# A change to a kernel

A Trainium2 kernel in Tile for eight cores. Each change is traced through the code before it is run; then its result is given, and at the end why.

## The inputs

From the reference program:

~~~python
kernel_name = 'mk_macaron_d1_jaxref_r8_677331'
~~~

The reference program's inputs, by name, type and shape, before any split over the cores:

~~~text
L0_attn_x: bfloat16 [4, 512, 256]
L0_attn_w_qkv: bfloat16 [768, 256]
L0_attn_b_qkv: bfloat16 [768]
L0_attn_w_out: bfloat16 [256, 256]
L0_attn_b_out: bfloat16 [256]
L0_ffn_Wr: bfloat16 [256, 12]
L0_ffn_br: bfloat16 [12]
L0_ffn_w1: bfloat16 [12, 256, 640]
L0_ffn_b1: bfloat16 [12, 640]
L0_ffn_w2: bfloat16 [12, 640, 256]
L0_ffn_b2: bfloat16 [12, 256]
L0_ffn_Wp1: bfloat16 [256, 128]
L0_ffn_bp1: bfloat16 [128]
L0_ffn_Wp2: bfloat16 [128, 1]
L0_ffn_bp2: bfloat16 [1]
~~~

## The kernel

This version passes the check below.

~~~python
import math
from contextlib import ExitStack
import ml_dtypes
import numpy as np
import concourse.bass as bass
import concourse.tile as tile
from concourse import mybir
from concourse.replica_groups import CoreAddress, get_dma_mask_from_physical, logical_to_physical_core_id
F32 = mybir.dt.float32
BF = mybir.dt.bfloat16
F16 = mybir.dt.float16
I32 = mybir.dt.int32
ACT = mybir.ActivationFunctionType
ALU = mybir.AluOpType
AX = mybir.AxisListType
ENG = mybir.EngineType
E, I, D, H = 12, 640, 256, 16
NI = I // 128
NB = 6
GROUPS = [list(range(8))]
def input_shard_spec():
    return {"L0_attn_x": (("core_a", "core_b"), "hbm", None)}
def _tables():
    bf = ml_dtypes.bfloat16
    start = 2.0 ** (-2.0 ** (-(math.log2(H) - 3)))
    slopes = np.array([start ** (i + 1) for i in range(H)], dtype=np.float32)
    lam = np.exp(-slopes.astype(np.float64))
    pos = np.arange(128)
    diff = pos[None, :] - pos[:, None]
    causal = np.where(diff >= 0, lam[:, None, None] ** np.maximum(diff, 0), 0.0)
    mask = np.zeros((128, 4, 4, 128))
    qdec = np.zeros((128, 2, 256))
    ldec = np.zeros((128, 2))
    for h in range(H):
        m, j, r = h // 8, (h % 8) // 2, h % 2
        mask[:, j, 2 * m + r, :] = causal[h]
        p0 = 16 * (h % 8)
        qdec[p0 : p0 + 16, m, :] = lam[h] ** (np.arange(256) + 1.0)[None, :]
        ldec[p0 : p0 + 16, m] = lam[h] ** 128
    kdec = lam[None, :] ** (127.0 - pos[:, None])
    diag = np.kron(np.eye(8), np.ones((16, 1)))
    par = np.stack([(pos // 16) % 2 == 0, (pos // 16) % 2 == 1], 1)
    slot = pos[:, None] + 128.0 * np.arange(NB)[None, :]
    return {
        "f32": np.concatenate([np.eye(128), slot, kdec, ldec, diag, par], 1).astype(np.float32),
        "b16": np.concatenate([np.eye(128), diff > 0, np.tile(np.arange(256.0) + 1, (128, 1)), pos[:, None] + 1, pos[:, None] + 129], 1).astype(bf),
        "row": np.tile(np.arange(768.0), (128, 1)).astype(np.float16),
        "mask": mask.reshape(128, 2048).astype(bf),
        "qdec": qdec.reshape(128, 512).astype(bf),
        "half": np.stack([np.full((128, 1), float(r % 2)) for r in range(8)]).astype(np.float32),
    }
def kernel(tc, ins, outs):
    nc = tc.nc
    out = outs[0]
    es = ExitStack()
    const = es.enter_context(tc.sbuf_pool(name="const", bufs=1))
    work = es.enter_context(tc.sbuf_pool(name="work", bufs=2))
    hpool = es.enter_context(tc.sbuf_pool(name="hp", bufs=3))
    psum = es.enter_context(tc.psum_pool(name="psum", bufs=1))
    banks = [psum.tile([128, 512], F32, name=f"bank{i}") for i in range(8)]
    turn = [0]
    def ps():
        turn[0] = (turn[0] + 1) % 8
        return banks[turn[0]]
    tabs = {k: nc.inline_tensor(v, name="tab_" + k) for k, v in _tables().items()}
    nc.scalar.preload_act_table_set("natural_log_exp_and_others")
    es.enter_context(tc.manual_schedule(engines={ENG.PE, ENG.Activation, ENG.DVE, ENG.SP}))
    xin = const.tile([128, 2, D], BF, name="xin")
    nc.sync.dma_start(out=xin[:], in_=ins["L0_attn_x"][0].rearrange("(t p) d -> p t d", p=128))
    tf = const.tile([128, 162], F32, name="tf")
    nc.sync.dma_start(out=tf[:], in_=tabs["f32"][:, :])
    ident, slot, kdec, ldec, diag, par = tf[:, 0:128], tf[:, 128:134], tf[:, 134:150], tf[:, 150:152], tf[:, 152:160], tf[:, 160:162]
    tb = const.tile([128, 514], BF, name="tb")
    nc.scalar.dma_start(out=tb[:], in_=tabs["b16"][:, :])
    identb, tri, iota, tok = tb[:, 0:128], tb[:, 128:256], tb[:, 256:512], tb[:, 512:514]
    wr = const.tile([128, 2, E], BF, name="wr")
    nc.scalar.dma_start(out=wr[:], in_=ins["L0_ffn_Wr"][:, :].rearrange("(k p) e -> p k e", p=128))
    brt = const.tile([128, E], BF, name="brt")
    nc.gpsimd.dma_start(out=brt[:], in_=ins["L0_ffn_br"][:].partition_broadcast(128))
    bpad = const.tile([128, I + D], BF, name="bpad")
    nc.vector.memset(bpad[:], 0.0)
    nc.scalar.dma_start(out=bpad[0:E, 0:I], in_=ins["L0_ffn_b1"][:, :])
    nc.scalar.dma_start(out=bpad[0:E, I:], in_=ins["L0_ffn_b2"][:, :])
    rows = const.tile([128, 768], F16, name="rows")
    brow = const.tile([128, 1024], BF, name="brow")
    esel = const.tile([128, E, 256], BF, name="esel")
    for e in range(E):
        nc.gpsimd.tensor_copy(esel[:, e, :], ident[:, e : e + 1].to_broadcast([128, 256]))
    nc.gpsimd.memset(brow[:], 0.0)
    w1, w2 = [], []
    for e in range(E):
        a = const.tile([128, 2, I], BF, name=f"w1_{e}")
        b = const.tile([128, NI, D], BF, name=f"w2_{e}")
        nc.sync.dma_start(out=a[:], in_=ins["L0_ffn_w1"][e].rearrange("(k p) i -> p k i", p=128))
        nc.sync.dma_start(out=b[:], in_=ins["L0_ffn_w2"][e].rearrange("(k p) d -> p k d", p=128))
        if e == 0:
            nc.sync.dma_start(out=rows[:], in_=tabs["row"][:, :])
        w1.append(a)
        w2.append(b)
    wp1 = const.tile([128, 2, 128], BF, name="wp1")
    nc.sync.dma_start(out=wp1[:], in_=ins["L0_ffn_Wp1"][:, :].rearrange("(k p) f -> p k f", p=128))
    pb = const.tile([128, 3], BF, name="pb")
    nc.sync.dma_start(out=pb[:, 0:1], in_=ins["L0_ffn_bp1"][:].rearrange("(p o) -> p o", o=1))
    nc.sync.dma_start(out=pb[:, 1:2], in_=ins["L0_ffn_Wp2"][:, :])
    nc.sync.dma_start(out=pb[:, 2:3], in_=ins["L0_ffn_bp2"][:].partition_broadcast(128))
    wqkv = const.tile([128, 6, D], BF, name="wqkv")
    nc.sync.dma_start(out=wqkv[:], in_=ins["L0_attn_w_qkv"][:, :].rearrange("(k p) d -> p k d", p=128))
    wo = const.tile([128, 2, D], BF, name="wo")
    nc.sync.dma_start(out=wo[:], in_=ins["L0_attn_w_out"][:, :].rearrange("(k p) d -> p k d", p=128))
    nc.sync.dma_start(out=brow[0:1, 0:768], in_=ins["L0_attn_b_qkv"][:].rearrange("(o f) -> o f", o=1))
    nc.sync.dma_start(out=brow[0:1, 768:1024], in_=ins["L0_attn_b_out"][:].rearrange("(o f) -> o f", o=1))
    qdec = const.tile([128, 2, 256], BF, name="qdec")
    nc.sync.dma_start(out=qdec[:], in_=tabs["qdec"][:, :].rearrange("p (a b) -> p a b", a=2))
    mask = const.tile([128, 4, 512], BF, name="mask")
    nc.sync.dma_start(out=mask[:], in_=tabs["mask"][:, :].rearrange("p (a b) -> p a b", a=4))
    pid = nc.gpsimd.partition_id()
    half = const.tile([128, 1], F32, name="half")
    nc.gpsimd.dma_start(out=half[:], in_=tabs["half"][bass.ds(pid, 1), :, :].rearrange("o p f -> p (o f)"))
    pidv = nc.vector.partition_id()
    base = (pidv // 2) * 2
    basep = (nc.tensor.partition_id() // 2) * 2
    full = const.tile([128, 8, 2 * D], BF, name="full")
    nc.gpsimd.memset(full[:], 0.0)
    onesb = const.tile([128, 128], BF, name="onesb")
    nc.vector.memset(onesb[:], 1.0)
    epsb = const.tile([128, 1], F32, name="epsb")
    nc.vector.memset(epsb[:], 1e-5)
    for b in (6, 7):
        nc.vector.memset(banks[b][:], 0.0)
    def xchg(dst, src):
        with tc.collective(replica_groups=GROUPS, shared_outs=[dst[:]], sems=1) as cc:
            inc = cc.remote_dma_broadcast_einops(dst[:], src, remote_sem=cc.sems[0], repeat="R p f -> S p R f")
            cc.wait_inc(cc.sems[0], inc, acquire=[dst[:]])
    def stats(xt, produce=None, second=None):
        st = work.tile([128, 2, 6], F32, name="lnst")
        mv = work.tile([128, 2, 2], F32, name="lnmv")
        for t in range(2):
            if produce:
                produce(t)
            nc.vector.bn_stats(st[:, t, :], xt[:, t, :])
        for t in range(2):
            nc.vector.bn_aggr(mv[:, t, :], st[:, t, :])
        rstd = work.tile([128, 2], F32, name="rstd")
        nc.scalar.activation(rstd[:], mv[:, :, 1], ACT.Ln, bias=epsb[:])
        nc.scalar.activation(rstd[:], rstd[:], ACT.Exp, scale=-0.5)
        if second:
            second()
        nm = work.tile([128, 2], F32, name="nm")
        nc.vector.scalar_tensor_tensor(nm[:], mv[:, :, 0], -1.0, rstd[:], ALU.mult, ALU.mult)
        return mv, rstd, nm
    def normalize(xt, mv, rstd, nm, split, name="xn"):
        xn = work.tile([128, 2, D], BF, name=name)
        for t in range(2):
            if split and t == 0:
                nc.vector.tensor_scalar(xn[:, t, :], xt[:, t, :], mv[:, t, 0:1], rstd[:, t : t + 1], ALU.subtract, ALU.mult)
            else:
                nc.scalar.activation(xn[:, t, :], xt[:, t, :], ACT.Identity, bias=nm[:, t : t + 1], scale=rstd[:, t : t + 1])
        return xn
    pw = ps()
    for k in range(2):
        nc.tensor.matmul(pw[:, 0:E], onesb[:], wr[:, k, :], start=k == 0, stop=k == 1)
    wsum = const.tile([128, E], F32, name="wsum")
    nc.vector.tensor_copy(wsum[:], pw[:, 0:E])
    def warm(n, bank):
        for _ in range(n):
            nc.tensor.matmul(banks[bank][:], onesb[:], esel[:, 0:2, :].rearrange("p a c -> p (a c)"), start=True, stop=True)
    def ffn(xt, exact, name, during, after, st):
        parts = [work.tile([128, 2, D], BF, name="xhi")]
        if not exact:
            parts.append(work.tile([128, 2, D], BF, name="xlo"))
        hs = []
        for t in range(2):
            bank = ps()
            pt = bank[:].bitcast(BF) if exact else bank[:]
            for k in range(2):
                nc.tensor.transpose(pt[:, k * 128 : k * 128 + 128], xt[:, t, k * 128 : k * 128 + 128], identb if exact else ident)
            src = pt[:, 0:256].rearrange("p (k c) -> p k c", k=2)
            nc.scalar.copy(parts[0][:, :, t * 128 : t * 128 + 128], src)
            hs.append(src)
        mv, rstd, nm = st()
        if exact:
            br = const.tile([128, E], F32, name="br")
            nc.vector.tensor_copy(br[:], brt[:])
            gp["br"] = br
        xn = normalize(xt, mv, rstd, nm, False)
        if not exact:
            for t in range(2):
                c = slice(t * 128, t * 128 + 128)
                nc.vector.tensor_tensor(parts[1][:, :, c], hs[t], parts[0][:, :, c], ALU.subtract)
        shift = work.tile([128, 2, E], F32, name="shift")
        for t in range(2):
            nc.vector.scalar_tensor_tensor(shift[:, t, :], wsum[:], nm[:, t : t + 1], gp["br"][:], ALU.mult, ALU.add)
        pl = ps()
        for t in range(2):
            n = 0
            for part in parts:
                for k in range(2):
                    nc.tensor.matmul(pl[:, t * E : t * E + E], part[:, k, t * 128 : t * 128 + 128], wr[:, k, :],
                                     start=n == 0, stop=n == 2 * len(parts) - 1)
                    n += 1
        warm(2, 7)
        lg = work.tile([128, 2, E], F32, name="lg")
        mx = work.tile([128, 2, 8], F32, name="mx")
        mk = work.tile([128, 2, E], BF, name="mk")
        for t in range(2):
            nc.vector.scalar_tensor_tensor(lg[:, t, :], pl[:, t * E : t * E + E], rstd[:, t : t + 1], shift[:, t, :], ALU.mult, ALU.add)
        for t in range(2):
            nc.vector.max(mx[:, t, :], lg[:, t, :])
        nc.vector.tensor_tensor(mk[:], lg[:], mx[:, :, 2:3].to_broadcast([128, 2, E]), ALU.is_ge)
        pr = banks[6]
        nc.tensor.matmul(pr[:, 24:36], onesb[:], mk[:, 0, :], start=True, stop=False)
        nc.tensor.matmul(pr[:, 24:36], onesb[:], mk[:, 1, :], start=False, stop=True)
        nc.tensor.matmul(pr[:, 0:12], tri, mk[:, 0, :], start=True, stop=True)
        nc.tensor.matmul(pr[:, 12:24], tri, mk[:, 1, :], start=True, stop=False)
        nc.tensor.matmul(pr[:, 12:24], onesb[:], mk[:, 0, :], start=False, stop=True)
        warm(1, 7)
        iv = work.tile([128, 2 * E], I32, name="iv")
        nc.vector.tensor_scalar(iv[0:1, 0:E], pr[0:1, 24:36], 1.0, None, ALU.max)
        pos1 = work.tile([128, 2, E], F32, name="pos1")
        rank = pr[:, 0:24].rearrange("p (t e) -> p t e", t=2)
        nc.vector.scalar_tensor_tensor(pos1[:], rank, 1.0, mk[:], ALU.add, ALU.mult)
        def w(ap, eng, e, two=False):
            return ap.shape_from_register(eng.shape_register(e + (E if two else 0)))
        Yt = const.tile([128, 2, 1024], BF, name="Yt")
        S, X, h = {}, {}, {}
        def onehot(e):
            S[e] = hpool.tile([128, 2, 256], BF, name="S")
            for t in range(2):
                o, i = (S[e][:, t, :], iota) if e < 2 else (w(S[e][:, t, :], nc.vector, e), w(iota, nc.vector, e))
                nc.vector.tensor_scalar(o, i, pos1[:, t, e : e + 1], None, ALU.is_equal)
        def gather(e):
            g = banks[5]
            for k in range(2):
                for t in range(2):
                    nc.tensor.matmul(w(g[:, k * 256 : k * 256 + 256], nc.tensor, e), xn[:, t, k * 128 : k * 128 + 128],
                                     w(S[e][:, t, :], nc.tensor, e), start=t == 0, stop=t == 1)
            X[e] = hpool.tile([128, 2, 256], BF, name="X")
            nc.vector.tensor_copy(w(X[e][:], nc.vector, e, True), w(g[:].rearrange("p (k c) -> p k c", k=2), nc.vector, e, True))
        def up(e):
            h[e] = hpool.tile([128, NI, 256], BF, name="h")
            for i in range(NI):
                bank = banks[4] if i == 4 else banks[e % 2 + 2 * (i // 2)]
                c = (e % 2 if i == 4 else i % 2) * 256
                o = w(bank[:, c : c + 256], nc.tensor, e)
                for k in range(2):
                    nc.tensor.matmul(o, w1[e][:, k, i * 128 : i * 128 + 128], w(X[e][:, k, :], nc.tensor, e), start=k == 0, stop=False)
                nc.tensor.matmul(o, bpad[:, i * 128 : i * 128 + 128], w(esel[:, e, :], nc.tensor, e), start=False, stop=True)
                if i == 1:
                    nc.scalar.activation(w(h[e][:, 0:2, :], nc.scalar, e, True),
                                         w(bank[:].rearrange("p (k c) -> p k c", k=2), nc.scalar, e, True), ACT.Relu)
                elif i == 3:
                    nc.vector.tensor_scalar(w(h[e][:, 2:4, :], nc.vector, e, True),
                                            w(bank[:].rearrange("p (k c) -> p k c", k=2), nc.vector, e, True), 0.0, None, ALU.max)
                elif i == 4:
                    nc.scalar.activation(w(h[e][:, 4, :], nc.scalar, e), w(bank[:, c : c + 256], nc.scalar, e), ACT.Relu)
        def down(e):
            y = banks[6 + e % 2]
            for k in range(2):
                if e == E - 1:
                    y = banks[7 - k]
                o = w(y[:, k * 256 : k * 256 + 256], nc.tensor, e)
                for i in range(NI):
                    nc.tensor.matmul(o, w2[e][:, i, k * 128 : k * 128 + 128], w(h[e][:, i, :], nc.tensor, e), start=i == 0, stop=False)
                nc.tensor.matmul(o, bpad[:, I + k * 128 : I + k * 128 + 128], w(esel[:, e, :], nc.tensor, e), start=False, stop=True)
            if e == E - 1:
                flip(2)
                flip(3)
                for k in range(2):
                    nc.scalar.copy(Yt[:, k, bass.ds(offr[e], 256)], banks[7 - k][:, k * 256 : k * 256 + 256])
                return
            nc.scalar.copy(Yt[:, :, bass.ds(offr[e], 256)], y[:].rearrange("p (k c) -> p k c", k=2))
        why = "counts of a 0/1 mask over the 256 tokens of the core, clamped to 1..256"
        why2 = "exclusive prefix sums of counts that add up to 768"
        def shapes(eng, et, both):
            _, cnt = nc.values_load_multi_w_load_instructions(iv[0:1, 0:E], engines=[et], min_val=1, max_val=256,
                                                              skip_runtime_bounds_check_because=why)
            one, two, row = eng.to_reg(1), eng.to_reg(2), eng.to_reg(256)
            for g0 in range(0, E, 4):
                eng.move_shape([eng.shape_register(e) for e in range(g0, g0 + 4)],
                               [[(one, cnt[e]), (one, one), (one, one), (one, one)] for e in range(g0, g0 + 4)])
                if both:
                    eng.move_shape([eng.shape_register(E + e) for e in range(g0, g0 + 4)],
                                   [[(one, cnt[e]), (row, two), (one, one), (one, one)] for e in range(g0, g0 + 4)])
        onehot(0)
        onehot(1)
        shapes(nc.tensor, ENG.PE, False)
        shapes(nc.vector, ENG.DVE, True)
        shapes(nc.scalar, ENG.Activation, True)
        gather(0)
        off = work.tile([128, 16 + E], F32, name="off")
        tmp = work.tile([128, 16 + E], F32, name="offb")
        nc.vector.memset(off[:, 0:17], 0.0)
        nc.vector.memset(tmp[:, 0:16], 0.0)
        nc.vector.tensor_copy(off[:, 17 : 16 + E], pr[:, 24:35])
        src, dst = off, tmp
        for sh in (1, 2, 4, 8):
            nc.vector.tensor_tensor(dst[:, 16:], src[:, 16:], src[:, 16 - sh : 16 + E - sh], ALU.add)
            src, dst = dst, src
        offs = src[:, 16:]
        nc.vector.tensor_copy(iv[0:1, E:], offs[0:1, :])
        _, offr = nc.values_load_multi_w_load_instructions(iv[0:1, E:], engines=[ENG.Activation], min_val=0, max_val=768,
                                                           skip_runtime_bounds_check_because=why2)
        up(0)
        mine = work.tile([128, 2 * E], F32, name="mine")
        nc.vector.tensor_copy(mine[:, E:], pr[:, 24:36])
        ex = work.tile([128, 2, E], F32, name="ex")
        nc.vector.tensor_tensor(ex[:], lg[:], mx[:, :, 0:1].to_broadcast([128, 2, E]), ALU.subtract)
        nc.scalar.activation(ex[:], ex[:], ACT.Exp)
        gather(1)
        onehot(2)
        z = work.tile([128, 2, 1], F32, name="z")
        nc.vector.reduce_sum(z[:], ex[:], axis=AX.X)
        nc.vector.reciprocal(z[:], z[:])
        q = work.tile([128, 2, E], F32, name="q")
        nc.vector.scalar_tensor_tensor(q[:], ex[:], 1.0, z[:].to_broadcast([128, 2, E]), ALU.subtract, ALU.mult)
        nc.scalar.activation(q[:], q[:], ACT.Exp)
        up(1)
        gather(2)
        onehot(3)
        nc.vector.tensor_tensor(q[:], q[:], mk[:], ALU.mult)
        s = work.tile([128, 2, 1], F32, name="s")
        nc.vector.reduce_sum(s[:], q[:], axis=AX.X)
        nc.vector.reciprocal(s[:], s[:])
        nc.vector.tensor_tensor(q[:], q[:], s[:].to_broadcast([128, 2, E]), ALU.mult)
        ehl = work.tile([128, 2, 2, E], BF, name="ehl")
        nc.vector.tensor_copy(ehl[:, 0], q[:])
        nc.vector.tensor_tensor(ehl[:, 1], q[:], ehl[:, 0], ALU.subtract)
        down(0)
        up(2)
        gather(3)
        onehot(4)
        pe = banks[6]
        for n in range(4):
            nc.tensor.matmul(pe[:, 0:E], onesb[:], ehl[:, n // 2, n % 2, :], start=n == 0, stop=n == 3)
        nc.vector.tensor_copy(mine[:, 0:E], pe[:, 0:E])
        down(1)
        every = const.tile([128, 8, 2 * E], F32, name="every_" + name)
        xchg(every, mine[:])
        after()
        pm1 = work.tile([128, 2, E], F32, name="pm1")
        nc.vector.tensor_tensor(pm1[:], offs.rearrange("p (o e) -> p o e", o=1).to_broadcast([128, 2, E]), mk[:], ALU.mult)
        nc.vector.tensor_tensor(pm1[:], pm1[:], pos1[:], ALU.add)
        top = work.tile([128, 2, 8], F32, name="top")
        for t in range(2):
            nc.vector.max(top[:, t, :], pm1[:, t, :])
        nc.vector.tensor_scalar(top[:, :, 0:3], top[:, :, 0:3], 1.0, None, ALU.subtract)
        ST = const.tile([128, NB, 256], BF, name="ST")
        hots = {}
        def hot(n):
            t, k = n // 3, n % 3
            hots[n] = const.tile([128, 768], BF, name=f"hot{n}")
            nc.vector.tensor_scalar(hots[n][:], rows[:], top[:, t, k : k + 1], None, ALU.is_equal)
        rt = work.tile([128, NB], F32, name="rt")
        def rowtok():
            pt = banks[5]
            for b in range(NB):
                for n in range(6):
                    nc.tensor.matmul(pt[:, b : b + 1], hots[n][:, b * 128 : b * 128 + 128], tok[:, n // 3 : n // 3 + 1],
                                     start=n == 0, stop=n == 5)
            nc.vector.tensor_copy(rt[:], pt[:, 0:NB])
        def scatter_cols(b):
            nc.vector.tensor_scalar(ST[:, b, :], iota, rt[:, b : b + 1], None, ALU.is_equal)
        ws = work.tile([128, NB], F32, name="ws")
        def rowweights():
            tot = work.tile([128, 2 * E], F32, name="tot")
            nc.vector.tensor_reduce(tot[:], every[:].rearrange("p r f -> p f r"), op=ALU.add, axis=AX.X)
            yield
            nc.vector.tensor_scalar(tot[:, E:], tot[:, E:], 1.0, None, ALU.max)
            yield
            nc.vector.reciprocal(tot[:, E:], tot[:, E:])
            yield
            we = work.tile([128, E + 1], F32, name="we")
            nc.vector.memset(we[:, 0:1], 0.0)
            nc.vector.scalar_tensor_tensor(we[:, 1:], tot[:, 0:E], 0.5, tot[:, E:], ALU.mult, ALU.mult)
            yield
            dw = work.tile([128, E], F32, name="dw")
            nc.vector.tensor_tensor(dw[:], we[:, 1:], we[:, 0:E], ALU.subtract)
            stp = work.tile([128, NB, E], F32, name="stp")
            nc.vector.tensor_tensor(stp[:], slot.rearrange("p (b o) -> p b o", o=1).to_broadcast([128, NB, E]),
                                    offs.rearrange("p (o e) -> p o e", o=1).to_broadcast([128, NB, E]), ALU.is_ge)
            yield
            nc.vector.tensor_tensor(stp[:], stp[:], dw[:].rearrange("p (o e) -> p o e", o=1).to_broadcast([128, NB, E]), ALU.mult)
            yield
            nc.vector.tensor_reduce(ws[:], stp[:], op=ALU.add, axis=AX.X)
            yield
        po, pp = banks[5], banks[4]
        Y = const.tile([128, NB, 256], BF, name="Y")
        def flip(b):
            pt = banks[(0, 2, 1, 3, 0, 2)[b]][:].bitcast(BF)
            for k in range(2):
                nc.tensor.transpose(pt[:, k * 128 : k * 128 + 128], Yt[:, k, b * 128 : b * 128 + 128], identb)
            if b % 2:
                nc.scalar.activation(Y[:, b, :], pt[:, 0:256], ACT.Copy, scale=ws[:, b : b + 1])
            else:
                nc.vector.tensor_scalar(Y[:, b, :], pt[:, 0:256], ws[:, b : b + 1], None, ALU.mult)
        def scatter(b):
            for t in range(2):
                nc.tensor.matmul(po[:, t * 256 : t * 256 + 256], ST[:, b, t * 128 : t * 128 + 128], Y[:, b, :],
                                 start=b == 0 and t == 0 and not exact, stop=b == NB - 1, skip_group_check=True)
        weights = rowweights()
        for e in range(2, E):
            if e + 1 < E:
                up(e + 1)
            if e + 2 < E:
                gather(e + 2)
            if e + 3 < E:
                onehot(e + 3)
            if exact and e >= E - 2:
                warm(2, 5)
            if e == E - 2:
                flip(0)
                flip(1)
            down(e)
            if e < 8:
                hot(e - 2)
            if e == 8:
                rowtok()
            if 5 <= e < 9:
                next(weights, None)
                if e > 5:
                    next(weights, None)
            if e >= 9:
                scatter_cols(2 * e - 18)
                scatter_cols(2 * e - 17)
        if exact:
            for t in range(2):
                nc.tensor.matmul(po[:, t * 256 : t * 256 + 256], identb, xt[:, t, :], start=t == 0, stop=False, skip_group_check=True)
        for b in range(2):
            scatter(b)
        during(0)
        flip(4)
        flip(5)
        during(1)
        for b in range(2, 4):
            scatter(b)
        for k in range(2):
            for b in range(NB):
                nc.tensor.matmul(pp[:, k : k + 1], Y[:, b, k * 128 : k * 128 + 128], onesb[:, 0:1], start=b == 0, stop=b == NB - 1)
        for b in range(4, NB):
            scatter(b)
        pm = work.tile([128, 2, 2], BF, name="pm")
        nc.vector.tensor_copy(pm[:, 0, :], pp[:, 0:2])
        nc.vector.tensor_tensor(pm[:, 1, :], pp[:, 0:2], pm[:, 0, :], ALU.subtract)
        pall = const.tile([128, 8, 4], BF, name="pall_" + name)
        xchg(pall, pm[:].rearrange("p a k -> p (a k)"))
        turn[0] = 5
        pu = banks[4]
        def gate():
            warm(2 if exact else 4, 3)
            for n in range(8):
                nc.tensor.matmul(pu[:, 0:1], wp1[:, n % 2, :], pall[:, bass.ds(basep + n // 4, 1), n % 4 : n % 4 + 1].rearrange("p r f -> p (r f)"),
                                 start=n == 0, stop=n == 7)
            u = work.tile([128, 1], F32, name="u")
            nc.scalar.activation(u[:], pu[:, 0:1], ACT.Relu, bias=gp["bp1"][:], scale=1.0 / 256)
            warm(1, 3)
            nc.tensor.matmul(pu[:, 8:9], gp["wp2"][:], u[:], start=True, stop=True)
        during(2, po, gate)
        return po, pu[:, 8:9]
    gp = {}
    def prep_gate():
        gp["wp2"] = const.tile([128, 128], F32, name="wp2")
        nc.vector.tensor_copy(gp["wp2"][:], pb[:, 1:2].to_broadcast([128, 128]))
        gp["bp1"] = const.tile([128, 1], F32, name="bp1")
        nc.vector.tensor_copy(gp["bp1"][:], pb[:, 0:1])
        gp["zthr"] = const.tile([128, 1], F32, name="zthr")
        nc.vector.tensor_scalar(gp["zthr"][:], pb[:, 2:3], -1.0, math.log(0.7 / 0.3), ALU.mult, ALU.add)
    wT = const.tile([128, 2, 768], BF, name="wT")
    woT = const.tile([128, 2, D], BF, name="woT")
    kh = const.tile([128, 2, H, 32], BF, name="kh")
    vp = const.tile([128, 2, H, 32], BF, name="vp")
    sa = const.tile([128, 2, 8, 16], BF, name="sa")
    sb = const.tile([128, 2, 8, 16], BF, name="sb")
    dh = const.tile([128, 8], F32, name="dh")
    bq = const.tile([128, 4], F32, name="bq")
    x8 = const.tile([128, 2, D], F32, name="x8")
    xb = const.tile([128, 2, D], F32, name="xb")
    spec = {}
    sel = const.tile([128, 2, 128], BF, name="sel")
    ga = const.tile([128, 2], F32, name="ga")
    bkr = const.tile([128, 2, 2], F32, name="bkr")
    onerow = const.tile([128, 256], BF, name="onerow")
    def prep_early():
        nc.gpsimd.memset(onerow[:], 0.0)
        nc.gpsimd.memset(onerow[0:1, :], 1.0)
        nc.gpsimd.memset(kh[:], 0.0)
        nc.gpsimd.memset(vp[:], 0.0)
        nc.scalar.activation(x8[:], xin[:], ACT.Copy, scale=0.8)
    def prep_pair(pair, bank, eng):
        pt = banks[bank][:].bitcast(BF)
        for m in range(2):
            for k in range(2):
                nc.tensor.transpose(pt[:, (k * 2 + m) * 128 : (k * 2 + m) * 128 + 128],
                                    wqkv[:, 2 * pair + m, k * 128 : k * 128 + 128], identb)
        eng(wT[:, :, pair * 256 : pair * 256 + 256], pt[:, 0:512].rearrange("p (k c) -> p k c", k=2))
    def prep_bias():
        pc = banks[6]
        for n in range(4):
            nc.tensor.matmul(pc[:, n : n + 1], brow[:, n * 128 : n * 128 + 128], onerow[:, 0:1], start=True, stop=True)
        nc.vector.tensor_copy(bq[:], pc[:, 0:4])
        for r in range(2):
            nc.vector.tensor_scalar(bkr[:, :, r], bq[:, 2:4], par[:, r : r + 1], None, ALU.mult)
    def tail(stage, po=None, gate=None):
        if stage == 0:
            prep_gate()
            nc.vector.tensor_scalar(dh[:], diag, half[:], None, ALU.mult)
        elif stage == 1:
            prep_pair(0, 6, nc.scalar.copy)
            prep_pair(1, 7, nc.vector.tensor_copy)
        else:
            prep_pair(2, 0, nc.scalar.copy)
            def pick():
                warm(5, 3)
                z = banks[4][:, 8:9]
                for n, op in enumerate((ALU.is_le, ALU.is_gt)):
                    nc.vector.scalar_tensor_tensor(sel[:, n, :], z.to_broadcast([128, 128]), gp["zthr"][:], identb, op, ALU.mult)
                nc.vector.tensor_scalar(ga[:, 0:1], z, gp["zthr"][:], 0.8, ALU.is_gt, ALU.mult)
                nc.vector.tensor_scalar(ga[:, 1:2], ga[:, 0:1], -1.0, 1.0, ALU.mult, ALU.add)
            pv = po[:].rearrange("p (t d) -> p t d", t=2)
            sa_ = stats(pv, second=lambda: [nc.vector.scalar_tensor_tensor(xb[:, t, :], pv[:, t, :], 0.2, x8[:, t, :], ALU.mult, ALU.add) for t in range(2)])
            gate()
            spec["a"] = normalize(pv, *sa_, False, "xna")
            spec["b"] = normalize(xb, *stats(xb, second=pick), True, "xnb")
    def prep_out():
        pt = ps()[:].bitcast(BF)
        for m in range(2):
            for k in range(2):
                nc.tensor.transpose(pt[:, (k * 2 + m) * 128 : (k * 2 + m) * 128 + 128], wo[:, m, k * 128 : k * 128 + 128], identb)
        nc.scalar.copy(woT[:], pt[:, 0:512].rearrange("p (k c) -> p k c", k=2))
    def attention(po1, z):
        hi = work.tile([128, 2, D], BF, name="xhi")
        for k in range(2):
            pt = ps()
            for t in range(2):
                for n, v in enumerate("ab"):
                    nc.tensor.matmul(pt[:, t * 128 : t * 128 + 128], spec[v][:, t, k * 128 : k * 128 + 128], sel[:, n, :], start=n == 0, stop=n == 1)
            if k:
                nc.scalar.copy(hi[:, k, :], pt[:, 0:256])
            else:
                nc.vector.tensor_copy(hi[:, k, :], pt[:, 0:256])
        prep_bias()
        qT = const.tile([128, 2, 256], BF, name="qT")
        kT = const.tile([128, 2, 2, 256], BF, name="kT")
        qd = const.tile([128, 2, 256], BF, name="qd")
        qd1 = const.tile([128, 2, 128], BF, name="qd1")
        pqk = [ps(), ps()]
        for m in range(2):
            for w_ in range(2):
                for k in range(2):
                    nc.tensor.matmul(pqk[m][:, w_ * 256 : w_ * 256 + 256], wT[:, k, w_ * 256 + m * 128 : w_ * 256 + m * 128 + 128],
                                     hi[:, k, :], start=k == 0, stop=k == 1)
        pkv = [ps(), ps()]
        for v in (1, 0):
            for t in range(2):
                c = t * 256
                nc.tensor.matmul(pkv[v][:, c : c + 256], onerow[:, 0:128], brow[:, 256 + v * 256 : 512 + v * 256], start=True, stop=False)
                for k in range(2):
                    nc.tensor.matmul(pkv[v][:, c : c + 256], hi[:, k, t * 128 : t * 128 + 128], wT[:, k, 256 + v * 256 : 512 + v * 256],
                                     start=False, stop=k == 1)
        nc.scalar.activation(qT[:, 0, :], pqk[0][:, 0:256], ACT.Identity, bias=bq[:, 0:1])
        for r in range(2):
            nc.scalar.activation(kT[:, 0, r, :], pqk[0][:, 256:512], ACT.Identity, bias=bkr[:, 0, r : r + 1], scale=par[:, r : r + 1])
        nc.vector.tensor_scalar(qT[:, 1, :], pqk[1][:, 0:256], bq[:, 1:2], None, ALU.add)
        for r in range(2):
            nc.vector.tensor_scalar(kT[:, 1, r, :], pqk[1][:, 256:512], bq[:, 3:4], par[:, r : r + 1], ALU.add, ALU.mult)
        for r in range(2):
            def head(ap):
                return ap.rearrange("p (t h d) -> p t h d", t=2, h=H)[:, :, r::2, :]
            nc.scalar.copy(vp[:, :, r::2, 16 * r : 16 * r + 16], head(pkv[1][:]))
            nc.vector.tensor_tensor(kh[:, :, r::2, 16 * r : 16 * r + 16], head(pkv[0][:]),
                                    kdec[:, r::2].rearrange("p (t h o) -> p t h o", t=1, o=1).to_broadcast([128, 2, 8, 16]), ALU.mult)
        nc.gpsimd.tensor_tensor(qd1[:], qT[:, :, 128:256], qdec[:, :, 0:128], ALU.mult)
        nc.gpsimd.tensor_tensor(qd[:], qT[:], qdec[:], ALU.mult)
        sc = const.tile([128, 2, 4, 4, 128], BF, name="sc")
        raw = const.tile([128, 5, 512], BF, name="raw")
        nr = [0]
        def scores(t, js):
            for j in js:
                pS = ps()
                for m in range(2):
                    for r in range(2):
                        c = (2 * m + r) * 128
                        nc.tensor.matmul(pS[:, c : c + 128], kT[32 * j : 32 * j + 32, m, r, t * 128 : t * 128 + 128],
                                         qT[32 * j : 32 * j + 32, m, t * 128 : t * 128 + 128], start=True, stop=True)
                d_ = sc[:, t, j, :, :].rearrange("p i s -> p (i s)")
                n = nr[0]
                if (t * 4 + j) not in (0, 3, 6):
                    nc.scalar.copy(raw[:, n, :], pS[:])
                    (nc.gpsimd if n in (0, 2) else nc.vector).tensor_tensor(d_, raw[:, n, :], mask[:, j, :], ALU.mult)
                    nr[0] += 1
                else:
                    nc.vector.tensor_tensor(d_, pS[:], mask[:, j, :], ALU.mult)
        pv = ps()
        for t in range(2):
            for m in range(2):
                for r in range(2):
                    for j in range(4):
                        c = (t * 2 + m) * 16
                        h = 8 * m + 2 * j + r
                        nc.tensor.matmul(pv[32 * j : 32 * j + 32, c : c + 16], kh[:, t, h, :], vp[:, t, h, 16 * r : 16 * r + 16],
                                         start=t == 0 and m == 0 and r == 0, stop=r == 1, skip_group_check=True)
        kv = work.tile([128, 2, 2, 16], F32, name="kv")
        nc.vector.tensor_copy(kv[:].rearrange("p t m d -> p (t m d)"), pv[:, 0:64])
        ls = work.tile([128, 2, 16], F32, name="ls")
        nc.vector.tensor_tensor(ls[:], kv[:, 0], ldec.rearrange("p (m o) -> p m o", o=1).to_broadcast([128, 2, 16]), ALU.mult)
        lsb = work.tile([128, 2, 16], BF, name="lsb")
        nc.vector.tensor_tensor(lsb[:], ls[:], kv[:, 1], ALU.add)
        lall = const.tile([128, 8, 32], BF, name="lall")
        xchg(lall, lsb[:].rearrange("p m d -> p (m d)"))
        for t in range(2):
            nc.scalar.activation(x1[:, t, :], xin[:, t, :], ACT.Copy, scale=ga[:, 0:1])
        for t in range(2):
            nc.vector.scalar_tensor_tensor(x1[:, t, :], po1[:, t * 256 : t * 256 + 256], ga[:, 1:2], x1[:, t, :], ALU.mult, ALU.add)
        ps()
        scores(0, range(4))
        nc.vector.tensor_tensor(sb[:], kv[:, 0].rearrange("p m (o d) -> p m o d", o=1).to_broadcast([128, 2, 8, 16]),
                                diag.rearrange("p (a j o) -> p a j o", a=1, o=1).to_broadcast([128, 2, 8, 16]), ALU.mult)
        scores(1, range(4))
        prep_out()
        po = ps()
        oT = const.tile([128, 2, 256], BF, name="oT")
        for t in range(2):
            for j in range(4):
                for m in range(2):
                    for r in range(2):
                        c = m * 256 + t * 128
                        nc.tensor.matmul(po[32 * j : 32 * j + 32, c : c + 128], vp[:, t, 8 * m + 2 * j + r, :], sc[:, t, j, 2 * m + r, :],
                                         start=t == 0 and m == 0 and r == 0, stop=False, skip_group_check=True)
        for m in range(2):
            nc.tensor.matmul(po[:, m * 256 + 128 : m * 256 + 256], sb[:, m].rearrange("p j d -> p (j d)"), qd1[:, m, :],
                             start=False, stop=False, skip_group_check=True)
        nc.vector.tensor_tensor(sa[:], lall[:, bass.ds(base, 1), :].rearrange("p r (m o d) -> p (r m) o d", m=2, o=1).to_broadcast([128, 2, 8, 16]),
                                dh[:].rearrange("p (a j o) -> p a j o", a=1, o=1).to_broadcast([128, 2, 8, 16]), ALU.mult)
        for m in range(2):
            nc.tensor.matmul(po[:, m * 256 : m * 256 + 256], sa[:, m].rearrange("p j d -> p (j d)"), qd[:, m, :],
                             start=False, stop=True, skip_group_check=True)
        pw = [ps(), ps()]
        for t in range(2):
            src = po[:].rearrange("p (m t s) -> p m t s", m=2, t=2)[:, :, t, :]
            (nc.vector.tensor_copy if t else nc.scalar.copy)(oT[:, :, t * 128 : t * 128 + 128], src)
            nc.tensor.matmul(pw[t][:, 0:256], onerow[:, 0:128], brow[:, 768:1024], start=True, stop=False)
        for t in range(2):
            for m in range(2):
                nc.tensor.matmul(pw[t][:, 0:256], oT[:, m, t * 128 : t * 128 + 128], woT[:, m, :], start=False, stop=m == 1)
        return pw
    x1 = const.tile([128, 2, D], F32, name="x1")
    x2 = const.tile([128, 2, D], F32, name="x2")
    pw = attention(*ffn(xin, True, "a", tail, prep_early, lambda: stats(xin)))
    def residual(t):
        nc.vector.tensor_tensor(x2[:, t, :], pw[t][:, 0:256], x1[:, t, :], ALU.add)
    pre = stats(x2, residual)
    po, z = ffn(x2, False, "b", lambda stage, po=None, gate=None: gate and gate(), lambda: None, lambda: pre)
    g = work.tile([128, 1], F32, name="g")
    nc.vector.tensor_scalar(g[:], z, gp["zthr"][:], -0.8, ALU.is_gt, ALU.mult)
    nc.vector.tensor_scalar(g[:], g[:], 1.0, None, ALU.add)
    x3 = const.tile([128, 2, D], BF, name="x3")
    for t in range(2):
        nc.vector.scalar_tensor_tensor(x3[:, t, :], po[:, t * 256 : t * 256 + 256], g[:], x2[:, t, :], ALU.mult, ALU.add)
    src = x3[:].rearrange("p t d -> p (t d)")
    with tc.collective(replica_groups=GROUPS, shared_outs=[full[:]], sems=1) as cc:
        for arm in tc.SwitchCoreId([ENG.Pool], n=128):
            r = arm.logical % 8
            chip = arm.logical - r
            p0 = logical_to_physical_core_id(chip, 0)
            if r:
                to = CoreAddress.from_physical(p0)
                cc.remote_dma(full[:, r, :], src, remote_sem=cc.sems[0], pid=to.pnc, routing_id=to.rid,
                              dma_engine_mask=get_dma_mask_from_physical(arm.pa.phys, p0))
            else:
                total = sum(get_dma_mask_from_physical(logical_to_physical_core_id(chip + q, 0), p0).bit_count() for q in range(1, 8))
                cc.wait_entry_barrier(synchronizes=[full[:]])
                cc.wait_inc(cc.sems[0], total, acquire=[full[:]])
    res = out[:, :, :].rearrange("b (h t p) d -> p (b h) t d", h=2, t=2)
    nc.sync.dma_start(out=res[:, 0:1], in_=x3[:].rearrange("p (o t) d -> p o t d", o=1))
    nc.sync.dma_start(out=res[:, 1:8], in_=full[:, 1:8].rearrange("p r (t d) -> p r t d", t=2))
    es.close()
~~~

## The check

Each version is built for the chip and then run in the instruction-level simulator with its race detector on. The run must end, and the outputs must be finite and agree with the reference within bounds. A version can fail by a data race, a semaphore race, a deadlock, NaN or inf, wrong values, a read of memory that it has not written, or a refusal by the build. The simulator fills memory that was never written with NaN and refuses most reads of bytes that still belong to an earlier tile. Tile gives a tile its slot at its first write; tiles of one tag take their slots in the order in which the code first writes them, while other ready work may be reordered; a deadlock over slots is found when the kernel is built.

## Change 1, to the kernel above

~~~diff
--- before.py
+++ after.py
@@ -119,13 +119,13 @@
     pidv = nc.vector.partition_id()
     base = (pidv // 2) * 2
     basep = (nc.tensor.partition_id() // 2) * 2
-    full = const.tile([128, 8, 2 * D], BF, name="full")
-    nc.gpsimd.memset(full[:], 0.0)
+    near = const.tile([128, 3, 4 * D], BF, name="near")
+    far = const.tile([128, 4, 4 * D], BF, name="far")
     onesb = const.tile([128, 128], BF, name="onesb")
     nc.vector.memset(onesb[:], 1.0)
     epsb = const.tile([128, 1], F32, name="epsb")
     nc.vector.memset(epsb[:], 1e-5)
-    for b in (6, 7):
+    for b in (4, 6, 7):
         nc.vector.memset(banks[b][:], 0.0)
     def xchg(dst, src):
         with tc.collective(replica_groups=GROUPS, shared_outs=[dst[:]], sems=1) as cc:
@@ -256,8 +256,8 @@
         def down(e):
             y = banks[6 + e % 2]
             for k in range(2):
-                if e == E - 1:
-                    y = banks[7 - k]
+                if e == E - 1 and k:
+                    y = banks[4]
                 o = w(y[:, k * 256 : k * 256 + 256], nc.tensor, e)
                 for i in range(NI):
                     nc.tensor.matmul(o, w2[e][:, i, k * 128 : k * 128 + 128], w(h[e][:, i, :], nc.tensor, e), start=i == 0, stop=False)
@@ -266,7 +266,7 @@
                 flip(2)
                 flip(3)
                 for k in range(2):
-                    nc.scalar.copy(Yt[:, k, bass.ds(offr[e], 256)], banks[7 - k][:, k * 256 : k * 256 + 256])
+                    nc.scalar.copy(Yt[:, k, bass.ds(offr[e], 256)], banks[4 if k else 7][:, k * 256 : k * 256 + 256])
                 return
             nc.scalar.copy(Yt[:, :, bass.ds(offr[e], 256)], y[:].rearrange("p (k c) -> p k c", k=2))
         why = "counts of a 0/1 mask over the 256 tokens of the core, clamped to 1..256"
@@ -433,15 +433,18 @@
         during(1)
         for b in range(2, 4):
             scatter(b)
-        for k in range(2):
-            for b in range(NB):
-                nc.tensor.matmul(pp[:, k : k + 1], Y[:, b, k * 128 : k * 128 + 128], onesb[:, 0:1], start=b == 0, stop=b == NB - 1)
+        for b in range(NB):
+            for k in range(2):
+                nc.tensor.matmul(pp[:, k : k + 1], Y[:, b, k * 128 : k * 128 + 128], onesb[:, 0:1],
+                                 start=b == 0 and k == 0, stop=b == NB - 1, skip_group_check=True)
         for b in range(4, NB):
             scatter(b)
         pm = work.tile([128, 2, 2], BF, name="pm")
         nc.vector.tensor_copy(pm[:, 0, :], pp[:, 0:2])
         nc.vector.tensor_tensor(pm[:, 1, :], pp[:, 0:2], pm[:, 0, :], ALU.subtract)
-        pall = const.tile([128, 8, 4], BF, name="pall_" + name)
+        if not exact:
+            return po, pm
+        pall = const.tile([128, 8, 4], BF, name="pall")
         xchg(pall, pm[:].rearrange("p a k -> p (a k)"))
         turn[0] = 5
         pu = banks[4]
@@ -484,6 +487,8 @@
         nc.gpsimd.memset(onerow[0:1, :], 1.0)
         nc.gpsimd.memset(kh[:], 0.0)
         nc.gpsimd.memset(vp[:], 0.0)
+        nc.gpsimd.memset(near[:], 0.0)
+        nc.gpsimd.memset(far[:], 0.0)
         nc.scalar.activation(x8[:], xin[:], ACT.Copy, scale=0.8)
     def prep_pair(pair, bank, eng):
         pt = banks[bank][:].bitcast(BF)
@@ -648,28 +653,48 @@
     def residual(t):
         nc.vector.tensor_tensor(x2[:, t, :], pw[t][:, 0:256], x1[:, t, :], ALU.add)
     pre = stats(x2, residual)
-    po, z = ffn(x2, False, "b", lambda stage, po=None, gate=None: gate and gate(), lambda: None, lambda: pre)
-    g = work.tile([128, 1], F32, name="g")
-    nc.vector.tensor_scalar(g[:], z, gp["zthr"][:], -0.8, ALU.is_gt, ALU.mult)
-    nc.vector.tensor_scalar(g[:], g[:], 1.0, None, ALU.add)
-    x3 = const.tile([128, 2, D], BF, name="x3")
-    for t in range(2):
-        nc.vector.scalar_tensor_tensor(x3[:, t, :], po[:, t * 256 : t * 256 + 256], g[:], x2[:, t, :], ALU.mult, ALU.add)
-    src = x3[:].rearrange("p t d -> p (t d)")
-    with tc.collective(replica_groups=GROUPS, shared_outs=[full[:]], sems=1) as cc:
+    po, pm = ffn(x2, False, "b", lambda *a: None, lambda: None, lambda: pre)
+    pall = const.tile([128, 8, 4], BF, name="pallb")
+    cand = const.tile([128, 2, 2, D], BF, name="cand")
+    with tc.collective(replica_groups=GROUPS, shared_outs=[pall[:], near[:], far[:]], sems=3) as cc:
+        sp_, sn, sf = cc.sems
+        inc = cc.remote_dma_broadcast_einops(pall[:], pm[:].rearrange("p a k -> p (a k)"), remote_sem=sp_, repeat="R p f -> S p R f")
+        for t in range(2):
+            for v, c in enumerate((1.0, 0.2)):
+                nc.vector.scalar_tensor_tensor(cand[:, t, v, :], po[:, t * 256 : t * 256 + 256], c, x2[:, t, :], ALU.mult, ALU.add)
+        src = cand[:].rearrange("p t v d -> p (t v d)")
         for arm in tc.SwitchCoreId([ENG.Pool], n=128):
             r = arm.logical % 8
             chip = arm.logical - r
             p0 = logical_to_physical_core_id(chip, 0)
             if r:
                 to = CoreAddress.from_physical(p0)
-                cc.remote_dma(full[:, r, :], src, remote_sem=cc.sems[0], pid=to.pnc, routing_id=to.rid,
+                cc.remote_dma(near[:, r - 1, :] if r < 4 else far[:, r - 4, :], src, remote_sem=sn if r < 4 else sf, pid=to.pnc, routing_id=to.rid,
                               dma_engine_mask=get_dma_mask_from_physical(arm.pa.phys, p0))
             else:
-                total = sum(get_dma_mask_from_physical(logical_to_physical_core_id(chip + q, 0), p0).bit_count() for q in range(1, 8))
-                cc.wait_entry_barrier(synchronizes=[full[:]])
-                cc.wait_inc(cc.sems[0], total, acquire=[full[:]])
-    res = out[:, :, :].rearrange("b (h t p) d -> p (b h) t d", h=2, t=2)
-    nc.sync.dma_start(out=res[:, 0:1], in_=x3[:].rearrange("p (o t) d -> p o t d", o=1))
-    nc.sync.dma_start(out=res[:, 1:8], in_=full[:, 1:8].rearrange("p r (t d) -> p r t d", t=2))
+                for sem, dst, q0 in ((sn, near, 1), (sf, far, 4)):
+                    total = sum(get_dma_mask_from_physical(logical_to_physical_core_id(chip + q, 0), p0).bit_count() for q in range(q0, 4 if q0 < 4 else 8))
+                    cc.wait_inc(sem, total, acquire=[dst[:]])
+        cc.wait_inc(sp_, inc, acquire=[pall[:]])
+    warm(4, 3)
+    pu = banks[4]
+    for n in range(8):
+        nc.tensor.matmul(pu[:, 0:4], wp1[:, n % 2, :], pall[:, n // 4 :: 2, n % 4], start=n == 0, stop=n == 7)
+    u = work.tile([128, 4], F32, name="u4")
+    nc.scalar.activation(u[:], pu[:, 0:4], ACT.Relu, bias=gp["bp1"][:], scale=1.0 / 256)
+    nc.tensor.matmul(pu[:, 8:12], gp["wp2"][:], u[:], start=True, stop=True)
+    open_ = work.tile([128, 4], I32, name="gi")
+    nc.vector.tensor_scalar(open_[:], pu[:, 8:12], gp["zthr"][:], None, ALU.is_gt)
+    _, gv = nc.values_load_multi_w_load_instructions(open_[0:1, :], engines=[ENG.SP, ENG.Activation], min_val=0, max_val=1,
+                                                     skip_runtime_bounds_check_because="results of a comparison")
+    res = out[:, :, :].rearrange("b (h t p) d -> p (b h t) d", h=2, t=2)
+    def store(eng, r0, r1, src, k):
+        eng.dma_start(out=res[:, 2 * r0 : 2 * r1], in_=src[:, :, bass.ds(gv[k], 1), :].rearrange("p q v d -> p (q v) d"))
+    def rows_of(ap):
+        return ap.rearrange("p r (t v d) -> p (r t) v d", t=2, v=2)
+    store(nc.sync, 0, 1, cand[:], 0)
+    store(nc.scalar, 1, 2, rows_of(near[:, 0:1]), 0)
+    store(nc.sync, 2, 4, rows_of(near[:, 1:3]), 1)
+    store(nc.scalar, 4, 6, rows_of(far[:, 0:2]), 2)
+    store(nc.sync, 6, 8, rows_of(far[:, 2:4]), 3)
     es.close()
~~~

### Trace

**Step 1. Hunks in order.**
- Setup: `full` [128, 8, 512] goes; `near` [128, 3, 1024] and `far` [128, 4, 1024] come, unwritten there; bank 4 joins the zero memsets.
- `down(11)`: the k=1 half moves from bank 6 to bank 4, columns 256:512; the copy follows.
- Column sums `pp` (bank 4, columns 0:2): b outer, k inner, one `start`.
- `ffn` returns `po, pm` when not exact; `pall` now has the fixed name "pall".
- `prep_early`: Pool memsets of `near` and `far`.
- Ending: a collective with three semaphores, tiles `pallb` and `cand`, four gates in bank 4, `open_` I32, values on SP and Activation, five stores with a register offset.

**Step 2. Space.** Per partition `full` took 8192 bytes. `near` takes 6144, `far` 8192 and `cand` 2048; `x3` (1024) goes. Growth is about 7 KiB. Other large tiles are the weights (2 × 30720), `hots` (9216), `sc` (8192), `esel` (6144) and `hp` (about 14 KiB); with the rest, the sum stays below about 208 KiB.

**Step 3. Does bank 4 hold live data when `down(11)` writes it?** `up(11)` at e=10 uses bank 4 for i=4 with `c = (e % 2 ...) * 256` = 256, and the ACT Relu reads it into `h[11]`. `down(11)` needs `h[11]`, so its k=1 matmuls follow that read by data as well as by the tracked bank. Its `start` clears the bits of the bank; no other group is open in bank 4, because `pl` was consumed and `pp` has not begun. k=0 has y = `banks[6 + 11 % 2]` = bank 7, and k=1 gets bank 4. The copy reads `banks[4 if k else 7]` at k*256: bank 7 at 0:256, bank 4 at 256:512. These agree.

**Step 4. Is the tail beyond the count written?** The matmul writes cnt columns, and the copy reads 256. Bank 4 was zeroed by `for b in (4, 6, 7)`, and odd experts had written part of it with finite values. In the second `ffn`, the rotation matters: from `turn[0] = 5`, attention takes 6, 7, 0, 1, 2, 3, `pv`=4, 5, then scores 6, 7, 0, 1, 2, 3, 4, 5, `prep_out`=6, `po`=7, `pw`=0, 1. Bank 4 was last filled there with fp32 scores, and `pl` is bank 4 again. All is finite. The garbage lands in `Yt` at or past offr[11]+cnt = 768, which no flip reads (b=5 ends at 768), and offr[11]+256 ≤ 1024.

**Step 5. Do two column sums with one `start` add correctly?** First trip b=0, k=0: `start` clears the bank in all quadrants, column 0 is overwritten and its bit set. b=0, k=1 has no `start`: column 1's bit is clear, so it overwrites. From b=1 to b=5 both add. The Trainium skill's page PSUM — Partial Sum Buffer gives this idiom: `first_mm` on the first matmul only, with disjoint columns. The old nest, k outer, also gave each column the order b=0..5, so values do not move. `skip_group_check=True` stands on these calls.

**Step 6. Names after the early return.** `po, pm = ffn(...)` unpacks the PSUM bank and [128, 2, 2] BF. The first call still reaches `return po, pu[:, 8:9]`. `during` is `lambda *a: None`, good for one argument. `gp["wp2"]`, `gp["bp1"]`, `gp["zthr"]` come from `prep_gate` in the first `ffn`. `pm` has no later writer in its pool.

**Step 7. Who writes `near` and `far` first?** `prep_early`, called as `after()` in the first `ffn`, on Pool, long before the last collective. On cores other than rank 0 nothing else writes them, so their stores read zeros, as `full` gave. At rank 0, can a remote write overtake the memset? Both tiles are in `shared_outs`, and a sender broadcasts in the same collective before its arm.

**Step 8. Is the removed `wait_entry_barrier` missed?** It stood in the rank-0 arm, where that core sent nothing. Now every core, rank 0 included, first runs `remote_dma_broadcast_einops`, the form that `xchg` uses with no explicit barrier. `xchg` is printed with only a broadcast and `wait_inc`, so a broadcast has to take the entry wait itself. Whether that covers the other two shared outputs lies in the builder; the lines show one collective listing all three, and nothing contradicts it. A small doubt stays.

**Step 9. Semaphore counts.** Rank 0 waits `sn` for q=1..3 and `sf` for q=4..7; senders use `sn if r < 4 else sf`, into `near[:, r - 1, :]` (0..2) or `far[:, r - 4, :]` (0..3). Masks and totals use the same function. `sp_` has only the broadcast's increments. Each wait takes the whole total, so no subset meets it.

**Step 10. Can the waits form a ring?** Rank 0's Pool issues its broadcast, then waits on `sn`, `sf`, then `sp_`. A sender's Pool issues its broadcast, then a remote DMA needing `cand`, then waits on `sp_`. `cand` needs only `po` and `x2` on DVE, nothing from `pall`. Past the entry wait, no sender waits for rank 0 beyond its broadcast, already issued. The ring does not exist.

**Step 11. Gate arithmetic.** `pall[:, n // 4 :: 2, n % 4]` gives ranks 0, 2, 4, 6 for n<4 and 1, 3, 5, 7 after: [128, 4], one column per pair. n%4 = 2a+k, so k = n%2 matches `wp1[:, n % 2, :]`. `pu[:, 0:4]` is read by ACT into `u` before the matmul into 8:12, whose `start` clears bits only. The old g was 1 − 0.8·[z > zthr]; now v=0 is factor 1.0 and v=1 is 0.2, chosen by `is_gt`. Same meaning.

**Step 12. Operands.** `cand` on DVE has one PSUM input, `po`, and one SBUF input. `open_` has one PSUM input, a pointer scalar and an I32 SBUF output, the kind `iv` already is. The matmul of fp32 `wp2` and fp32 `u` only widens to four columns.

**Step 13. Stores.** `cand[:, :, ds(gv,1), :]` is [128, 2, 1, 256], merged to [128, 2, 256]; `res[:, 0:2]` matches. `rows_of(near[:, 1:3])`: r step 1024 is two t steps of 512, so (r t) merges to 4; `res[:, 4:8]` matches. Ranks 0,1 use gv[0]; 2,3 gv[1]; 4,5 gv[2]; 6,7 gv[3]. The `(b h t)` steps of `out` are uniform, and the five ranges are disjoint. SP runs stores 0, 1 and 3, ACT the others, and gv was loaded for both. The offset is along the free axis, partition in dim 0. The Trainium skill does not say whether the builder limits a register offset on an SBUF source; its DMA page does give the SBUF base an entry in the DGE table.

**Step 14. Weighing.** No fault was found. The riskiest new access is the remote write into `near` and `far` without an explicit entry barrier; `shared_outs=[pall[:], near[:], far[:]]` with the broadcast by every core closes it on the printed lines. Remaining doubts are a race there, or a builder refusal over the mixed collective or the register offset. The forecast is a pass.

Verdict before the run: it passes the check (chance of passing: 77 in 100).

### Result

The version passed the check.

## Why change 1 passed

A near version read memory that it had not written, or went out of bounds:

~~~text
concourse.bass_interp.WorkerFailure: Worker process crashed during simulation: 1 (exit code 1), 2 (exit code 1), 3 (exit code 1), 4 (exit code 1), 5 (exit code 1), 6 (exit code 1), 7 (exit code 1)
Worker 1 raised RuntimeError: Attempt to read data for psum tensor bank4_110 (id: 5) accessed memory that's partially uninitialized
(The other workers' errors are in this exception's `raised`, and on stderr.)
~~~

From that version to this one:

~~~diff
--- before.py
+++ after.py
@@ -126,5 +126,5 @@
     epsb = const.tile([128, 1], F32, name="epsb")
     nc.vector.memset(epsb[:], 1e-5)
-    for b in (6, 7):
+    for b in (4, 6, 7):
         nc.vector.memset(banks[b][:], 0.0)
     def xchg(dst, src):
~~~

The place most likely to break is the copy after `down(11)`. The change moves the k=1 half from bank 6 to `y = banks[4]`, where `w(...)` limits the matmuls to the expert's count of columns. The copy `banks[4 if k else 7][:, k * 256 : k * 256 + 256]` still reads all 256, columns 256:512.

In the first `ffn` little else has written that range: `pl` fills columns 0:24, and `up(e)` with i=4 writes columns from 256 only for odd e, again only as many as the count. The rest is covered by `for b in (4, 6, 7)` alone.

The near version has `(6, 7)`, and worker 1 stops with `psum tensor bank4_110` "partially uninitialized". The message names the bank, not the instruction. The copy is the likely reader, since the other reads of bank 4 up to then stay within written columns. In the kernel before change 1 the same copy read banks 7 and 6, both zeroed.

The rule, that a read such as this copy must touch only written memory, comes from the check and the message. The stale columns land in `Yt` at or past 768, which no `flip` reads, so by the code (not run on a chip) they affect no output.

The trace in hindsight. The forecast was right. Step 4 decided it, quoting the memset of bank 4; the last step ranked another access as riskier.

Step 10 is false in "then waits on `sn`, `sf`, then `sp_`" and in the sender that "waits on `sp_`": `wait_inc` by default only declares a count and holds no engine; the core's later reads and writes of the acquired buffers wait for it. That no ring exists stands.

Step 13 is false in "SP runs stores 0, 1 and 3, ACT the others": counted from 0, SP runs 0, 2 and 4, ACT 1 and 3.

Step 8 rested on a guess about the broadcast's entry wait. The pass settles for the checker the doubts about that barrier and the register offset.

To carry over. When a result that is written to a runtime count but read at full width moves to another PSUM bank, check that something has written the whole read range of the new bank first.
